# A change to a kernel

A Trainium2 kernel in raw Bass. Each change is traced through the code before it is run; then its result is given, and at the end why.

## The inputs

From the reference program:

~~~python
kernel_name = 'mk_seq_postln_d1_jaxref_r4_80aa3b'
~~~

The reference program's inputs, by name, type and shape:

~~~text
L0_attn_x: float32 [8, 512, 256]
L0_attn_ln1_w: float32 [256]
L0_attn_ln1_b: float32 [256]
L0_attn_Wqk: float32 [64, 256]
L0_attn_bqk: float32 [64]
L0_attn_Wv: float32 [512, 256]
L0_attn_bv: float32 [512]
L0_attn_Wg: float32 [512, 256]
L0_attn_bg: float32 [512]
L0_attn_Wo: float32 [256, 512]
L0_attn_bo: float32 [256]
L0_attn_ln2_w: float32 [256]
L0_attn_ln2_b: float32 [256]
L0_attn_gamma: float32 [4, 64]
L0_attn_beta: float32 [4, 64]
L0_attn_pos_emb: float32 [65]
L0_ffn_Wfc_s: float32 [256, 1024]
L0_ffn_bfc_s: float32 [1024]
L0_ffn_Wproj_s: float32 [1024, 256]
L0_ffn_bproj_s: float32 [256]
L0_ffn_Wr: float32 [256, 8]
L0_ffn_Wfc: float32 [8, 256, 1024]
L0_ffn_bfc: float32 [8, 1024]
L0_ffn_Wproj: float32 [8, 1024, 256]
L0_ffn_bproj: float32 [8, 256]
~~~

## The kernel

This version passes the check below. Parts that the changes do not touch are left out, as marked.

~~~python
from contextlib import ExitStack
import numpy as np
import concourse.bass as bass
from concourse import mybir
F32 = mybir.dt.float32
F32R = mybir.dt.float32r
BF16 = mybir.dt.bfloat16
I32 = mybir.dt.int32
U32 = mybir.dt.uint32
ALU = mybir.AluOpType
ACT = mybir.ActivationFunctionType
AX = mybir.AxisListType.X
P = 128
B, T, D = 8, 512, 256
N = B * T
QK = 64
E = 512
G = 64
MAX_REL = 32
HID = 1024
NE = 8
KD = D // P
KE = E // P
KH = HID // P
TT = T // P
NT = N // P
S = 512
ST = S // P
# ... lines 29 to 34 stand in the diff
ROUTED = BIG + SMALL
SLOTS = UNITS * HS
ROW = D + 2
NOWHERE = float(4 * N)
EPS = 1e-5
# ... lines 40 to 42 left out
def is_int(n):
    return isinstance(n, int)
def size(r, small):
    return HT if (r >= BIG if is_int(r) else small) else ST
def tiles(r, small):
    if r >= BIG if is_int(r) else small:
        return BIG * (ST - HT) + r * HT
    return r * ST
def need(engine, sem, n):
    if not is_int(n) or n > 0:
        engine.wait_ge(sem, n)
class Links:
    def __init__(self, engine, sem):
        self.engine, self.sem, self.base, self.k, self.loop = engine, sem, 0, 0, None
    def __call__(self, instruction):
        self.k += 1
        instruction.then_inc(self.sem, 1)
        self.engine.wait_ge(self.sem, self.base + self.k)
    def total(self):
        return self.base + self.k
    def at(self, base):
        self.base, self.k = base, 0
    def enter(self, step, first, per_step):
        if not self.loop:
            self.loop = (self.total(), per_step)
        self.at(self.loop[0] + (step - first) * per_step)
    def leave(self):
        assert self.k == self.loop[1], (self.k, self.loop)
    def end(self, steps):
        self.at(self.loop[0] + steps * self.loop[1])
        self.loop = None
def rsqrt(nc, link, y, half, v, tmp):
    link(nc.vector.tensor_single_scalar(half, v.bitcast(I32), 1, ALU.logical_shift_right))
    link(nc.vector.tensor_scalar(y.bitcast(I32), half, -1.0, RSQRT_SEED, ALU.mult, ALU.add))
    for _ in range(3):
        link(nc.vector.tensor_tensor(tmp, y, y, ALU.mult))
        link(nc.vector.scalar_tensor_tensor(tmp, tmp, -0.5, v, ALU.mult, ALU.mult))
        link(nc.vector.scalar_tensor_tensor(y, tmp, 1.5, y, ALU.add, ALU.mult))
def moments(nc, link, st, mean, var, tmp):
    part = lambda i: st[:, :, i]
    nc.vector.tensor_tensor(mean, part(1), part(4), ALU.add)
    nc.vector.tensor_tensor(tmp, part(1), part(4), ALU.subtract)
    link(nc.vector.tensor_tensor(var, part(2), part(5), ALU.add))
    nc.vector.tensor_scalar(mean, mean, 0.5, None, ALU.mult)
    nc.vector.scalar_tensor_tensor(tmp, tmp, 0.25, tmp, ALU.mult, ALU.mult)
    link(nc.vector.tensor_scalar(var, var, 1.0 / D, EPS, ALU.mult, ALU.add))
    link(nc.vector.tensor_tensor(var, var, tmp, ALU.add))
def build(nc, a, out):
    ctx = ExitStack()
    def sem(name):
        return ctx.enter_context(nc.semaphore(name))
    XHL = nc.dram_tensor("x1_parts", (B, P, 2 * KD * T), F32, kind="Internal").ap()
    X1D = nc.dram_tensor("x1_rows", (N, D), F32, kind="Internal").ap()
    XS = nc.dram_tensor("slot_rows", (SLOTS, ROW), F32, kind="Internal").ap()
    YY = nc.dram_tensor("expert_results", (2 * N, D), F32, kind="Internal").ap()
    with ctx:
        keep = lambda n, s, t: ctx.enter_context(nc.sbuf_tensor("k_" + n, s, t))
# ... lines 100 to 103 left out
        wstage = keep("wstage", [P, 2, KD * HID], F32)
        wfc1 = [keep(f"wfc1{p}", [P, KD, HID], F32R) for p in "hl"]
        wpj1 = [keep(f"wpj1{p}", [P, KH, D], F32R) for p in "hl"]
        bfc = [keep(f"bfc{i}", [P, KH], F32) for i in range(2)]
        bpj_raw = [keep(f"bpj_raw{i}", [2, D], F32) for i in range(2)]
# ... lines 109 to 113 left out
def attention(nc, a, shared):
    ident, ones2, mask2, logits = (shared[k] for k in ("ident", "ones2", "mask2", "logits"))
    wstage, wfc1, wpj1, bpj_raw, bpj = (shared[k] for k in ("wstage", "wfc1", "wpj1", "bpj_raw", "bpj"))
    row_t, row_h = shared["row_t"], shared["row_h"]
    bfc = shared["bfc"]
    XHL, X1D, XS = shared["XHL"], shared["X1D"], shared["XS"]
    with ExitStack() as ctx:
        sb = lambda n, s, t=F32: ctx.enter_context(nc.sbuf_tensor("s_" + n, s, t))
        sem = lambda n: ctx.enter_context(nc.semaphore(n))
        pair = lambda n, s: [sb(n + p, s, F32R) for p in "hl"]
# ... lines 124 to 126 left out
        bias = sb("bias", [P, G])
# ... lines 128 to 153 left out
        x1 = sb("x1", [P, TT, D])
        x1T = sb("x1T", [P, KD, T])
        x1h, x1l = pair("x1", [P, KD, T])
        st = sb("st", [P, 2 * TT, 6])
        mean = sb("mean", [P, 2 * TT])
        var, rs, tmp = sb("var", [P, 2 * TT]), sb("rs", [P, 2 * TT]), sb("tmp", [P, 2 * TT])
        half = sb("half", [P, 2 * TT], I32)
# ... lines 161 to 164 left out
        bank = [ctx.enter_context(nc.psum_tensor(f"bank{i}", [P, 512], F32)) for i in range(8)]
        ld_v0, ld_c0, ld_c1, ld_c = sem("norm_consts_loaded"), sem("bias_rows_loaded"), sem("rope_loaded"), sem("consts_loaded")
        ld_w = [sem(f"{n}_loaded") for n in ("wv", "wqk", "wg", "wo")]
# ... lines 168 to 184 left out
        x1_view = X1D.rearrange("(b t p) d -> b p t d", b=B, p=P)
# ... lines 186 to 192 left out
        def steps(engine, step, last_in_loop=B - 1, end=B + 2):
# ... lines 194 to 203 left out
        def _(sp):
# ... lines 205 to 220 left out
            for h in range(2):
                sp.dma_start(bias[h * G:(h + 1) * G, :], skew).then_inc(ld_c, 16)
            def step(b):
                main, ahead, o, last = stages(b)
# ... lines 225 to 228 left out
                if last:
                    sp.wait_ge(x1_rd, c + 1)
                    sp.dma_start(bidx(x1_view, c), x1[:, :, :]).then_inc(x1_st, 16)
# ... lines 232 to 246 left out
                if is_int(b) and b == 0:
                    sp.wait_ge(wl_rd, 4)
                    sp.dma_start(wstage[:, :, :], a["wall"][NE]).then_inc(ld_s, 16)
            steps(sp, step, B - 2)
            sp.wait_ge(x1_st, 16 * B)
            sp.wait_ge(sh_st, 32 * B)
# ... lines 253 to 273 left out
        def _(act):
            copy = lambda o, i: nc.scalar.activation(o, i, ACT.Copy)
            def weights_hi(n):
                act.wait_ge(ld_w[n], 16)
                copy(weights[n][0][:], raws[n]).then_inc(wh_rd, 1)
            def x_transposed(b):
                for c in range(KD):
                    act.wait_ge(xT_mm, 2 * b + c + 1)
                    nc.scalar.activation(xT[:, c, :], bank[(7, 0)[c]][:, :], ACT.Identity, scale=vec[:, L1W + c:L1W + c + 1],
                                         bias=vec[:, L1B + c:L1B + c + 1]).then_inc(xT_ev, 1)
# ... lines 284 to 286 left out
            def step(b):
                main, ahead, o, last = stages(b)
# ... lines 289 to 292 left out
                if not is_int(b) or b >= 3:
                    act.wait_ge(lg_mm, b - 2)
                    copy(logits[:, bass.ds((b - 3) * TT, TT), :], bank[7][:, :].rearrange("p (t n) -> p t n", t=TT)[:, :, 0:NE]).then_inc(lg_ev, 1)
                if main:
                    for s in range(2):
                        act.wait_ge(q_mm, 2 * b + s + 1)
                        need(act, qkr_rd, 2 * (b - 1) + s + 1)
                        nc.scalar.activation(qk[:, s, :], bank[4 + s][:, :], ACT.Silu,
                                             bias=vec[:, BQK + s:BQK + s + 1]).then_inc(q_ev, 1)
                    act.wait_ge(kT_mm, b + 1)
                    copy(kT[:, :, :].rearrange("p t n -> p (t n)"), bank[4][:, :]).then_inc(kT_ev, 1)
                    for m in range(KE):
                        act.wait_ge(g_mm, 4 * b + m + 1)
                        nc.scalar.activation(u[:, m, :], bank[m][:, :], ACT.Silu,
                                             bias=vec[:, BG + m:BG + m + 1]).then_inc(g_ev, 1)
                    act.wait_ge(kv_mm, b + 1)
                    nc.scalar.activation(kv[QK:P, :], bank[6][QK:P, :], ACT.Copy, scale=1.0 / T).then_inc(kv_ev, 1)
# ... lines 310 to 335 left out
        def _(dve):
            link = Links(dve, dve_own)
            tt = nc.vector.tensor_tensor
            stt = nc.vector.scalar_tensor_tensor
            def norm(o, i, k):
                return nc.vector.tensor_scalar(o, i, mean[:, k:k + 1], rs[:, k:k + 1], ALU.subtract, ALU.mult)
            def rstd(lo, hi):
                moments(nc, link, st[:, lo:hi, :], mean[:, lo:hi], var[:, lo:hi], tmp[:, lo:hi])
                rsqrt(nc, link, rs[:, lo:hi], half[:, lo:hi], var[:, lo:hi], tmp[:, lo:hi])
            def stats(tiles, k, wait=None):
                for t, ap in enumerate(tiles):
                    if wait:
                        wait(t)
                    last = nc.vector.bn_stats(st[:, k + t, :], ap)
                link(last)
            def x_normed(b):
                need(dve, xT_mm, 2 * b)
                for t in range(TT):
                    last = norm(xn[:, t, :], x_in[:, t, :], t)
                last.then_inc(xn_ready, 1)
            def xT_rest(b):
                for c in range(KD):
                    dve.wait_ge(xTh_rd, 2 * b + c + 1)
                    tt(xTl[:, c, :], xT[:, c, :], xTh[:, c, :].bitcast(F32), ALU.subtract).then_inc(xTl_rd, 1)
            def two_rows(dst, src, n, before=0):
# ... lines 361 to 364 left out
                stt(dst, row_h[:, 0:n].bitcast(F32), mask2[:, 0:1], row_t[:, 0:n], ALU.mult, ALU.add).then_inc(tab_rd, 1)
            def step(b):
                main, ahead, o, last = stages(b)
                c = b - 2
                if last:
# ... lines 370 to 372 left out
                    tt(z[:, :, :], z[:, :, :], x_res[:, :, :], ALU.add).then_inc(res_used, 1)
# ... lines 374 to 385 left out
                if main:
# ... lines 387 to 394 left out
                    stt(heads[:, 1, :], qkr[:, 1, :], vec[:, GK + 1:GK + 2], heads[:, 1, :], ALU.mult, ALU.add).then_inc(heads_rd, 1)
                    stt(heads[:, 0, :], qkr[:, 1, :], vec[:, GQ + 1:GQ + 2], heads[:, 0, :], ALU.mult, ALU.add).then_inc(heads_rd, 1)
# ... lines 397 to 420 left out
                def x1_rest():
                    for k in range(KD):
                        dve.wait_ge(x1h_rd, 2 * c + k + 1)
                        tt(x1l[:, k, :], x1T[:, k, :], x1h[:, k, :].bitcast(F32), ALU.subtract).then_inc(x1l_rd, 1)
                def rest(m):
                    dve.wait_ge(uh_rd, 4 * b + m + 1)
                    tt(ul[:, m, :], u[:, m, :], uh[:, m, :].bitcast(F32), ALU.subtract).then_inc(ul_rd, 1)
                if main:
                    for m in range(KE):
                        dve.wait_ge(u_mm, 4 * b + m + 1)
                        tt(u[:, m, :], u[:, m, :], bank[1 + m][:, :], ALU.mult).then_inc(u_ml, 1)
# ... lines 432 to 442 left out
            def weights_lo(n):
                dve.wait_ge(wh_rd, n + 1)
                tt(weights[n][1][:], raws[n], weights[n][0][:].bitcast(F32), ALU.subtract).then_inc(wl_rd, 1)
# ... lines 446 to 463 left out
            tt(wrl[:, :, :], wr[:, :, :], wrh[:, :, :].bitcast(F32), ALU.subtract).then_inc(tab_rd, 1)
# ... lines 465 to 474 left out
        def _(pe):
# ... lines 476 to 480 left out
            def transposes(src, banks, done):
                for c in range(KD):
                    for t in range(TT):
                        last = tr(bank[banks[c]][:, t * P:(t + 1) * P], src[:, t, c * P:(c + 1) * P], ident[:, :])
                    last.then_inc(done, 1)
            def step(b):
                main, ahead, o, last = stages(b)
                c = b - 2
                at = lambda n: is_int(b) and b == n
# ... lines 490 to 535 left out
                if main:
# ... lines 537 to 547 left out
                    for m in range(KE):
                        pe.wait_ge(v_ev, 4 * b + m + 1)
                        rows = slice(m * P, (m + 1) * P)
# ... lines 551 to 571 left out
                if main:
                    pe.wait_ge(kv_ev, b + 1)
                    for m in range(KE):
                        if m < 3:
                            pe.wait_ge(g_ev, 4 * b + m + 2)
                        elif last:
                            pe.wait_ge(x1T_ev, 2 * c + 1)
                        rows = slice(m * P, (m + 1) * P)
                        out = bank[1 + m]
                        mm(out[:, :], kv[QK:P, rows], heads[QK:P, 0, :], start=True, stop=False)
                        for t in range(TT):
                            cols = slice(t * P, (t + 1) * P)
                            last_i = mm(out[:, cols], v[:, t, rows], att[:, t, :], start=False, stop=t == TT - 1)
                        last_i.then_inc(u_mm, 1)
                if last:
                    if at(2):
# ... lines 588 to 591 left out
                    if at(B):
                        pe.wait_ge(o_ev, 4 * B)
                    if at(B + 1):
                        pe.wait_ge(lg_ev, c)
                    for k in range(KD):
                        last_i = three(bank[7][0:NE, :], wrh[:, k, :], wrl[:, k, :], x1h[:, k, :], x1l[:, k, :], k == 0, k == KD - 1)
                    last_i.then_inc(lt_mm, 1)
            pe.wait_ge(ld_v0, 32)
            pe.wait_ge(xn_ready, 1)
            transposes(xn, (7, 0), xT_mm)
# ... lines 602 to 608 stand in the diff
    ident, ones2, mask2, logits = (shared[k] for k in ("ident", "ones2", "mask2", "logits"))
    wstage, wfc1, wpj1, bfc, bpj_raw, bpj = (shared[k] for k in ("wstage", "wfc1", "wpj1", "bfc", "bpj_raw", "bpj"))
    row_t, row_h = shared["row_t"], shared["row_h"]
    XHL, X1D, XS, YY = (shared[k] for k in ("XHL", "X1D", "XS", "YY"))
    with ExitStack() as ctx:
        sb = lambda n, s, t=F32: ctx.enter_context(nc.sbuf_tensor("s_" + n, s, t))
        sem = lambda n: ctx.enter_context(nc.semaphore(n))
        wfc = [[sb(f"wfc0{p}", [P, KD, HID], F32R) for p in "hl"], wfc1]
        wpj = [[sb(f"wpj0{p}", [P, KH, D], F32R) for p in "hl"], wpj1]
        rows = sb("rows", [P, NT, ROW])
        acc = sb("acc", [P, NT, D])
        xh = [sb(f"blk_xh{i}", [P, KD, S], F32R) for i in range(2)]
        xl = [sb(f"blk_xl{i}", [P, KD, S], F32R) for i in range(2)]
        xb = sb("xb", [P, ST, ROW])
# ... lines 623 to 626 left out
        y = sb("y", [P, ST, D])
        dest = [sb(f"dest{i}", [P, ST], I32) for i in range(2)]
        gate = [sb(f"gate{i}", [P, ST]) for i in range(2)]
        PAIRS = NT * ROW // (2 * TT * D)
        pairs = [rows[:, :, :].rearrange("p t n -> p (t n)")[:, i * 2 * TT * D:(i + 1) * 2 * TT * D] for i in range(PAIRS)]
        rt = [y[:, i, :].rearrange("p (e t) -> p e t", e=NE) for i in range(4)]
        choice = [xb[:, i, 0:NE * NT].rearrange("p (e t) -> p e t", e=NE) for i in range(2)]
        both = sb("both", [P, NE * NT], BF16)
        cnt = sb("cnt", [P, 8, NT])
        small_t = sb("small", [P, max(NE * MOST, BIG * NE)])
        n_big, n_small, start_big, start_small = (sb(n, [P, NE]) for n in ("n_big", "n_small", "start_big", "start_small"))
        pos = [sb(f"pos{i}", [P, NT], I32) for i in range(2)]
        owner_f = sb("owner_f", [P, ROUTED])
        owner = sb("owner", [P, ROUTED], I32)
# ... lines 641 to 643 left out
        st = sb("mst", [P, 2 * TT, 6])
        m_now, r_now, var, tmp = (sb(n, [P, 2 * TT]) for n in ("m_now", "r_now", "mvar", "mtmp"))
        half = sb("mhalf", [P, 2 * TT], I32)
        mean, rs = sb("mmean", [P, NT]), sb("mrs", [P, NT])
# ... lines 648 to 653 stand in the diff
        w_rd, bpj_rd = [sem(f"expert_{n}_split") for n in ("fc", "pj")], sem("expert_bias_split")
        fc_mm, h_ev, hh_rd, hl_rd, pj_mm = (sem(n) for n in ("fc_product", "h_ready", "hh_ready", "hl_ready", "proj_product"))
        t_mm, xh_rd, xl_rd = sem("slots_transposed"), sem("slots_hi_ready"), sem("slots_lo_ready")
        y_ev, y_out = sem("y_evacuated"), sem("results_scattered")
        cum_rd, tri_rd, st_rd = sem("counts_read"), sem("masks_ready"), sem("statistics_ready")
        meta_rd = sem("slots_meta_ready")
        acc_rd = sem("acc_ready")
# ... lines 661 to 663 left out
        dve_own = sem("vector_own2")
        tot_rd, o_rd, o_out = sem("totals_ready"), sem("out_ready"), sem("out_stored")
        yy_rd = sem("pairs_summed")
        block = ctx.enter_context(nc.Block())
        x1_view = X1D.rearrange("(t p) d -> p t d", p=P)
        xs_view = (XS[0:BIG * S, :].rearrange("(r t p) w -> r p t w", t=ST, p=P),
                   XS[BIG * S:, :].rearrange("(r t p) w -> r p t w", t=HT, p=P))
# ... lines 671 to 697 stand in the diff
                src = XHL[bass.ds(n, 1)].rearrange("b p (q n) -> (b p) q n", q=2)
                for q, dst in enumerate((xh, xl)):
                    sp.dma_start(dst[i][:, :, :].bitcast(F32).rearrange("p k n -> p (k n)"), src[:, q, :]).then_inc(ld_xT[i], 16)
            parts(0, 0)
            sp.dma_start(cst[:, :], a["route"]).then_inc(ld_c, 16)
# ... lines 703 to 709 stand in the diff
            sp.wait_ge(own_rd, 1)
            def expert(r, i, small=False):
                e = sp.value_load(owner[0:1, bass.ds(r, 1)], min_val=0, max_val=NE - 1)
                w = a["wall"][bass.ds(e, 1)].rearrange("e p a n -> (e p) a n")
                for c in range(2):
                    need(sp, w_rd[c], r * 4)
                    sp.dma_start(wstage[:, c, :], w[:, c, :]).then_inc(ld_w[c], 16)
                    if c == 0:
                        if is_int(r) and r == 0:
                            for k in range(2):
                                sp.wait_ge(sent[k], 16 * NT)
                        need(sp, t_mm, r * 2)
                        need(sp, meta_rd, r)
# ... lines 723 to 729 stand in the diff
            expert(1, 1)
            for first, rounds, small in ((2, (BIG - 3) // 2, False), (BIG + 1, (SMALL - 3) // 2, True)):
                with sp.Fori(0, rounds) as m:
                    for i in range(2):
# ... lines 734 to 739 stand in the diff
                sp.dma_start(pairs[i][:, k * TT * D:(k + 1) * TT * D].rearrange("p (t d) -> p t d", t=TT), src).then_inc(ld_y[i], 16)
            for i in range(PAIRS):
                for k in range(2):
                    results(i, i, k)
            with sp.Fori(1, B // PAIRS) as m:
                for i in range(PAIRS):
                    before = (m - 1) * PAIRS + i
                    sp.wait_ge(yy_rd, before + 1)
                    results(m * PAIRS + i, i, 1)
                    sp.wait_ge(o_rd, (before + 1) * TT)
                    results(m * PAIRS + i, i, 0)
            sp.wait_ge(o_out, 16 * B)
        @block.gpsimd
        def _(pool):
            for k in range(2):
# ... lines 755 to 759 left out
                nc.gpsimd.tensor_scalar(rows[:, :, D], cst[:, TOK:TOK + NT], 1.0, float(k * N), ALU.mult, ALU.add)
                nc.gpsimd.tensor_scalar(rows[:, :, D + 1], cnt[:, 4 + k, :], 1.0, 0.0, ALU.mult, ALU.add).then_inc(rows_rd, 1)
                pool.wait_ge(rows_rd, k + 1)
                for t in range(NT):
                    pool.indirect_dma_start(XS, bass.IndirectOffsetOnAxis(pos[k][:, t:t + 1].bitcast(U32), 0),
                                            rows[:, t, :], None).then_inc(sent[k], 16)
            def scatter(r, i):
                for t in range(size(r, False)):
                    pool.wait_ge(y_ev, tiles(r, False) + t + 1)
                    pool.indirect_dma_start(YY, bass.IndirectOffsetOnAxis(dest[i][:, t:t + 1].bitcast(U32), 0), y[:, t, :], None,
# ... lines 770 to 776 stand in the diff
                    cols = slice(q * n, (q + 1) * n)
                    nc.gpsimd.tensor_scalar(w[:, cols], wstage[:, c, cols], 1.0, 0.0, ALU.mult, ALU.add).then_inc(whi_rd[c], 1)
            for r in range(ROUTED):
                if pool_splits(r + 2, False):
# ... lines 781 to 784 left out
            with pool.Fori(0, B // PAIRS) as m:
                for i in range(PAIRS):
                    pool.wait_ge(ld_y[i], m * 32 + 32)
                    nc.gpsimd.tensor_tensor(pairs[i][:, 0:TT * D], pairs[i][:, 0:TT * D], pairs[i][:, TT * D:], ALU.add).then_inc(yy_rd, 1)
# ... lines 789 to 801 stand in the diff
                    if kind == "T":
                        act.wait_ge(t_mm, r_next * 2 + j + 1)
# ... lines 804 to 836 stand in the diff
            tt, ts, stt, red = nc.vector.tensor_tensor, nc.vector.tensor_scalar, nc.vector.scalar_tensor_tensor, nc.vector.tensor_reduce
            per_expert = lambda ap: ap.rearrange("p (e t) -> p e t", e=1).to_broadcast([P, NE, NT])
            per_token = lambda ap: ap.rearrange("p (e t) -> p e t", t=1).to_broadcast([P, NE, NT])
            over_experts = lambda ap: ap.rearrange("p e t -> p t e")
            def shifted_logits():
                link(red(cnt[:, 0, :], logits[:, :, :], AX, ALU.max))
                tt(rt[0][:, :, :], logits[:, :, :].rearrange("p t e -> p e t"), per_expert(cnt[:, 0, :]), ALU.subtract).then_inc(d_rd, 1)
            def probabilities():
# ... lines 845 to 847 left out
                link(tt(rt[0][:, :, :], rt[1][:, :, :], per_expert(cnt[:, 1, :]), ALU.mult))
            def choose(k):
                link(red(cnt[:, 2 + k, :], over_experts(rt[0][:, :, :]), AX, ALU.max))
                link(tt(rt[2][:, :, :], rt[0][:, :, :], per_expert(cnt[:, 2 + k, :]), ALU.is_equal))
                link(tt(rt[2][:, :, :], rt[2][:, :, :], per_token(cst[:, KEY:KEY + NE]), ALU.mult))
                link(red(cnt[:, 6, :], over_experts(rt[2][:, :, :]), AX, ALU.max))
                link(tt(choice[k][:, :, :], rt[2][:, :, :], per_expert(cnt[:, 6, :]), ALU.is_equal))
                if k == 0:
                    link(stt(rt[0][:, :, :], choice[0][:, :, :], -2.0, rt[0][:, :, :], ALU.mult, ALU.add))
            def gates():
                tt(both[:, :], choice[0][:, :, :].rearrange("p e t -> p (e t)"), choice[1][:, :, :].rearrange("p e t -> p (e t)"),
                   ALU.add).then_inc(both_rd, 1)
                link(tt(cnt[:, 7, :], cnt[:, 2, :], cnt[:, 3, :], ALU.add))
                link(nc.vector.reciprocal(cnt[:, 7, :], cnt[:, 7, :]))
                for k in range(2):
                    last = tt(cnt[:, 4 + k, :], cnt[:, 2 + k, :], cnt[:, 7, :], ALU.mult)
                link(last)
# ... lines 865 to 872 left out
            def starts():
# ... lines 874 to 876 left out
                total = rt[2][:, :, NT - 1]
# ... lines 878 to 881 left out
                for n, first in ((n_big, start_big), (n_small, start_small)):
                    link(tt(over, n[:, :].rearrange("p (e k) -> p e k", e=1).to_broadcast([P, NE, NE]), before, ALU.mult))
                    link(red(first[:, :], over, AX, ALU.add))
                    if n is n_big:
# ... lines 886 to 889 left out
                        link(stt(n_small[:, :], n[:, :], -2.0, n_small[:, :], ALU.mult, ALU.add))
            def slots():
                link(tt(rt[2][:, :, :], rt[2][:, :, :], rt[1][:, :, :], ALU.subtract))
                link(tt(rt[2][:, :, :], rt[2][:, :, :], rt[3][:, :, :], ALU.add))
                link(stt(rt[1][:, :, :], per_token(n_big[:, :]), -float(S), rt[2][:, :, :], ALU.mult, ALU.add))
                link(ts(rt[3][:, :, :], rt[1][:, :, :], 0.0, None, ALU.is_ge))
                link(stt(rt[1][:, :, :], per_token(start_small[:, :]), float(HS), rt[1][:, :, :], ALU.mult, ALU.add))
                link(stt(rt[2][:, :, :], per_token(start_big[:, :]), float(S), rt[2][:, :, :], ALU.mult, ALU.add))
                link(ts(rt[1][:, :, :], rt[1][:, :, :], 1.0, float(BIG * S), ALU.mult, ALU.add))
                link(tt(rt[1][:, :, :], rt[1][:, :, :], rt[2][:, :, :], ALU.subtract))
                link(tt(rt[1][:, :, :], rt[1][:, :, :], rt[3][:, :, :], ALU.mult))
                link(tt(rt[2][:, :, :], rt[2][:, :, :], rt[1][:, :, :], ALU.add))
                for k in range(2):
                    link(tt(rt[k][:, :, :], choice[k][:, :, :], rt[2][:, :, :], ALU.mult))
                for k in range(2):
                    last = red(cnt[:, 6 + k, :], over_experts(rt[k][:, :, :]), AX, ALU.add)
                link(last)
                for k in range(2):
                    last = nc.vector.tensor_copy(pos[k][:, :], cnt[:, 6 + k, :])
                link(last)
            def owners():
                for k, (lo, n, first) in enumerate(((0, BIG, start_big), (BIG, SMALL, start_small))):
                    cmp = small_t[:, 0:n * NE].rearrange("p (r e) -> p r e", e=NE)
                    link(tt(cmp, cst[:, BLOCK:BLOCK + n].rearrange("p (r k) -> p r k", k=1).to_broadcast([P, n, NE]),
                            first[:, :].rearrange("p (r k) -> p r k", r=1).to_broadcast([P, n, NE]), ALU.is_ge))
                    link(red(owner_f[:, lo:lo + n], cmp, AX, ALU.add))
                ts(owner[:, :], owner_f[:, :], -1.0, None, ALU.add).then_inc(own_rd, 1)
            def split_piece(r, i, piece, small):
                c, q = piece // 4, piece % 4
# ... lines 919 to 925 stand in the diff
                    dve.wait_ge(whi_rd[c], (r - BIG - 1) * 4 + q + 1)
                else:
# ... lines 928 to 938 stand in the diff
                link(ts(row_t[:, 0:D], row_t[:, 0:D], mask2[:, 1:2], None, ALU.mult))
                stt(bpj[i][:, :], row_h[:, 0:D].bitcast(F32), mask2[:, 0:1], row_t[:, 0:D], ALU.mult, ALU.add).then_inc(bpj_rd, 1)
# ... lines 941 to 946 stand in the diff
                    if kind == "T":
                        cols = slice(0, size(r_next, small) * P)
                        dve.wait_ge(xh_rd, r_next * 2 + j + 1)
                        tt(xl[1 - i][:, j, cols], fcb[(bank0 + k) % 4][:, cols], xh[1 - i][:, j, cols].bitcast(F32), ALU.subtract).then_inc(xl_rd, 1)
                        continue
                    dve.wait_ge(hh_rd, n * KH + j + 1)
# ... lines 953 to 966 stand in the diff
                    slots_meta(r_next, 1 - i, small)
            dve.wait_ge(ld_c, 32)
            nc.vector.tensor_copy(trib[:, :, :], tri[:, :, :]).then_inc(tri_rd, 1)
            def counted(n, *args, **kw):
                if is_int(n):
                    if link.loop:
# ... lines 973 to 1018 stand in the diff
                    if is_int(n) and n == 1:
                        pe.wait_ge(cum_rd, 1)
                for t in range(ST if r is None else size(r, small)):
                    o = yb[i][t // 2][:, t % 2 * D:t % 2 * D + D]
                    cols = slice(t * P, (t + 1) * P)
                    if j == 0:
                        mm(o, ones2[:, :], bpj[w][:, :], start=t % 2 == 0, stop=False, skip_group_check=True)
                    hs = (hh[j % RING], hl[j % RING], hh[j % RING])
                    for p, ws in enumerate((1, 0, 0)):
                        last = mm(o, hs[p][:, cols], wpj[w][ws][:, j, :], start=False,
# ... lines 1029 to 1035 stand in the diff
                    if k >= 4:
                        okind, oj = plan[k - 4]
                        if okind == "fc":
                            pe.wait_ge(h_ev, n * KH + oj + 1)
                        else:
                            pe.wait_ge(xl_rd, r_next * 2 + oj + 1)
                    elif not first:
                        okind, oj = before[k - 4]
                        if okind == "fc":
                            pe.wait_ge(h_ev, (n - 1) * KH + oj + 1)
# ... lines 1046 to 1048 left out
                    if kind == "T":
                        if j == 0:
                            pe.wait_ge(ld_xb, r_next * 16 + 16)
                        for t in range(size(r_next, small)):
                            last = nc.tensor.transpose(b[:, t * P:(t + 1) * P], xb[:, t, j * P:(j + 1) * P], ident[:, :])
                        last.then_inc(t_mm, 1)
# ... lines 1055 to 1062 stand in the diff
                    cols = slice(0, P * (ST if r is None else size(r, small)))
                    for c in range(KD):
                        for p, (ws, xs) in enumerate(((0, xl), (1, xh), (0, xh))):
                            last = mm(b[:, cols], wfc[w][ws][:, c, rows_], xs[i][:, c, cols], start=c == 0 and p == 0,
                                      stop=c == KD - 1 and p == 2)
                    last.then_inc(fc_mm, 1)
# ... lines 1069 to 1075 stand in the diff
                if first:
                    pe.wait_ge(both_rd, 1)
                    pe.wait_ge(tri_rd, 1)
                    c = yb[1][0]
                    mm(c[:, 0:NE * NT], trib[:, 0, :], both[:, :], start=True, stop=True)
# ... lines 1081 to 1087 stand in the diff
BEFORE = FULL + MOST
BLOCK = BEFORE + NE * NE
TOK = BLOCK + BIG
GO_ON = TOK + NT
def constants():
# ... lines 1093 to 1096 left out
    route[:, BLOCK:BLOCK + BIG] = np.arange(BIG)
# ... lines 1098 to 1100 left out
    half = QK // 2
    freq = np.float32(10000.0) ** (-np.arange(half, dtype=np.float32) / np.float32(half))
# ... lines 1103 to 1109 left out
def layout(i):
    f = {k: np.asarray(v) for k, v in i.items()}
    A, F = "L0_attn_", "L0_ffn_"
# ... lines 1113 to 1120 left out
    rows = np.zeros((2, 2, E), np.float32)
# ... lines 1122 to 1126 left out
    wall = np.stack([np.stack([chunks(a).reshape(P, -1), chunks(b).reshape(P, -1)], 1)
                     for a, b in [*zip(f[F + "Wfc"], f[F + "Wproj"]), (f[F + "Wfc_s"], f[F + "Wproj_s"])]])
    bfc = np.concatenate([f[F + "bfc"], f[F + "bfc_s"][None]]).reshape(NE + 1, KH, P).transpose(0, 2, 1)
    bproj = np.repeat(np.concatenate([f[F + "bproj"], f[F + "bproj_s"][None]])[:, None, :], 2, 1)
# ... lines 1131 to 1144 left out
~~~

## The check

Each version is built for the chip and then run in the instruction-level simulator with its race detector on. The run must end, and the outputs must be finite and agree with the reference within bounds. A version can fail by a data race, a semaphore race, a deadlock, NaN or inf, wrong values, a read of memory that it has not written, or a refusal by the build. The simulator fills memory that was never written with NaN and refuses most reads of bytes that still belong to an earlier tile.

## Change 1, to the kernel above

~~~diff
--- before.py
+++ after.py
@@ -29,6 +29,7 @@
 HS = S // 2
 HT = HS // P
 SHARED = N // S
+FIRST = SHARED - 2
 UNITS = (2 * N - NE) // HS + NE
 BIG = (UNITS - NE) // 2
 SMALL = UNITS - 2 * BIG
@@ -602,7 +603,6 @@
             pe.wait_ge(tab_rd, 2)
             steps(pe, step, end=B + 3)
 STEP_LINKS = 34
-PAIR_LINKS = 15
 SMALL_LINKS = 3
 BLOCK_LINKS = 11
 def experts(nc, a, out, shared):
@@ -648,6 +648,7 @@
         fcb = [ctx.enter_context(nc.psum_tensor(f"fc_bank{i}", [P, 512], F32)) for i in range(4)]
         yb = [[ctx.enter_context(nc.psum_tensor(f"y_bank{i}{k}", [P, 512], F32)) for k in range(2)] for i in range(2)]
         ld_c, ld_rows, ld_xT = sem("route_consts_loaded"), sem("rows_loaded"), [sem(f"parts_loaded{i}") for i in range(2)]
+        ld_acc = sem("acc_loaded")
         ld_w = [sem(f"expert_{n}_loaded") for n in ("fc", "pj")]
         ld_b, ld_xb, ld_y = [sem(f"expert_biases_loaded{i}") for i in range(2)], sem("slots_loaded"), [sem(f"results_loaded{i}") for i in range(PAIRS)]
         whi_rd = [sem(f"expert_{n}_hi_ready") for n in ("fc", "pj")]
@@ -671,27 +672,36 @@
         yy_view = YY.rearrange("(k t p) d -> k p t d", k=2, p=P)
         out_view = out.rearrange("(b t p) d -> b p t d", b=B, p=P)
         PLAIN = [("fc", j) for j in range(KH)]
+        LATE = range(FIRST + ROUTED, SHARED + ROUTED)
         WITH_T = PLAIN[0:3] + [("T", 0)] + PLAIN[3:5] + [("T", 1)] + PLAIN[5:8]
+        def buffer(n, i, r):
+            return i if r is not None else 0 if late(n) else 1
+        def late(n):
+            return is_int(n) and n in LATE
         def pool_splits(r, small):
-            return BIG < r < ROUTED if is_int(r) else small
+            return BIG < r <= ROUTED if is_int(r) else small
+        n = LATE[-1]
+        SUMS = {(n, 0): (0, "sum"), (n, 1): (0, "statistics"), (n, 3): (0, "rstd"), (n, 5): (1, "sum"), (n, 6): (1, "statistics")}
+        NORMS = {(n, 5): (0, 1)}
         def order(blocks_fn, engine):
             blocks_fn(0, 0, PLAIN, 0)
             blocks_fn(1, 1, PLAIN, 0)
-            with engine.Fori(0, SHARED // 2 - 2) as m:
+            with engine.Fori(0, FIRST // 2 - 2) as m:
                 for i in range(2):
                     blocks_fn(m * 2 + 2 + i, i, PLAIN, 0)
-            blocks_fn(SHARED - 2, 0, PLAIN, 0)
-            blocks_fn(SHARED - 1, 1, WITH_T, 0, r_next=0)
-            blocks_fn(SHARED, 0, WITH_T, 2, r=0, r_next=1)
-            blocks_fn(SHARED + 1, 1, WITH_T, 0, r=1, r_next=2)
+            blocks_fn(FIRST - 2, 0, PLAIN, 0)
+            blocks_fn(FIRST - 1, 1, WITH_T, 0, r_next=0)
+            blocks_fn(FIRST, 0, WITH_T, 2, r=0, r_next=1)
+            blocks_fn(FIRST + 1, 1, WITH_T, 0, r=1, r_next=2)
             for first, rounds, small in ((2, (BIG - 3) // 2, False), (BIG + 1, (SMALL - 3) // 2, True)):
                 with engine.Fori(0, rounds) as m:
                     for i in range(2):
                         r = m * 2 + first + i
-                        blocks_fn(r + SHARED, i, WITH_T, 2 * (1 - i), r=r, r_next=r + 1, small=small)
+                        blocks_fn(r + FIRST, i, WITH_T, 2 * (1 - i), r=r, r_next=r + 1, small=small)
                 for r in (first + 2 * rounds, first + 2 * rounds + 1):
-                    more = r < ROUTED - 1
-                    blocks_fn(r + SHARED, r % 2, WITH_T if more else PLAIN, 2 * (1 - r % 2), r=r, r_next=r + 1 if more else None)
+                    blocks_fn(r + FIRST, r % 2, WITH_T if r < ROUTED - 1 else PLAIN, 2 * (1 - r % 2), r=r, r_next=r + 1)
+            for n in LATE:
+                blocks_fn(n, n % 2, PLAIN, 0)
         @block.sync
         def _(sp):
             def parts(n, i):
@@ -703,7 +713,8 @@
             sp.dma_start(tri[:, :, :], a["tri"]).then_inc(ld_c, 16)
             parts(1, 1)
             sp.dma_start(rows[:, :, 0:D], x1_view).then_inc(ld_rows, 16)
-            with sp.Fori(1, SHARED // 2) as m:
+            sp.dma_start(acc[:, FIRST * ST:, :], x1_view[:, FIRST * ST:, :]).then_inc(ld_acc, 16)
+            with sp.Fori(1, FIRST // 2) as m:
                 for i in range(2):
                     sp.wait_ge(fc_mm, (m * 2 + i - 1) * KH)
                     parts(m * 2 + i, i)
@@ -723,7 +734,7 @@
                         nt = size(r, small)
                         src = xs_view[0][bass.ds(r, 1)] if nt == ST else xs_view[1][bass.ds(r - BIG, 1)]
                         sp.dma_start(xb[:, 0:nt, :], src.rearrange("r p t w -> (r p) t w")).then_inc(ld_xb, 16)
-                sp.wait_ge(h_ev, (r + SHARED - 1) * KH)
+                sp.wait_ge(h_ev, (r + FIRST - 1) * KH)
                 sp.dma_start(bfc[i][:, :], a["bfc"][bass.ds(e, 1)].rearrange("e p n -> (e p) n")).then_inc(ld_b[i], 16)
                 sp.dma_start(bpj_raw[i][:, :], a["bproj"][bass.ds(e, 1)].rearrange("e p n -> (e p) n")).then_inc(ld_b[i], 16)
             expert(0, 0)
@@ -734,6 +745,15 @@
                         expert(m * 2 + first + i, i, small)
                 for r in (first + 2 * rounds, first + 2 * rounds + 1):
                     expert(r, r % 2)
+            for c in range(2):
+                sp.wait_ge(w_rd[c], ROUTED * 4)
+                sp.dma_start(wstage[:, c, :], a["wall"][NE][:, c, :]).then_inc(ld_w[c], 16)
+            sp.wait_ge(h_ev, LATE[0] * KH - KH)
+            sp.dma_start(bfc[0][:, :], a["bfc"][NE]).then_inc(ld_b[0], 16)
+            sp.dma_start(bpj_raw[0][:, :], a["bproj"][NE]).then_inc(ld_b[0], 16)
+            for n in LATE:
+                sp.wait_ge(fc_mm, (n - 1) * KH)
+                parts(n - ROUTED, n % 2)
             sp.wait_ge(y_out, 16 * UNITS * HT)
             def results(b, i, k):
                 src = yy_view[k].rearrange("p (b t) d -> b p t d", t=TT)[bass.ds(b, 1)].rearrange("b p t d -> (b p) t d")
@@ -770,7 +790,7 @@
                                             bounds_check=2 * N - 1, oob_is_err=False).then_inc(y_out, 16)
             def weights_hi(r, c):
                 pool.wait_ge(ld_w[c], r * 16 + 16)
-                pool.wait_ge((fc_mm, pj_mm)[c], (r + SHARED - 1) * KH)
+                pool.wait_ge((fc_mm, pj_mm)[c], (r + FIRST - 1) * KH)
                 w = (wfc, wpj)[c][r % 2][0][:].rearrange("p k n -> p (k n)")
                 n = KD * HID // 4
                 for q in range(4):
@@ -789,13 +809,14 @@
         @block.scalar
         def _(act):
             def y_results(r, i, small=False):
-                act.wait_ge(pj_mm, (r + SHARED + 1) * KH)
+                act.wait_ge(pj_mm, (r + FIRST + 1) * KH)
                 act.wait_ge(meta_rd, r + 1)
                 need(act, y_out, tiles(r, small) * 16)
                 for t in range(size(r, small)):
                     nc.scalar.activation(y[:, t, :], yb[i][t // 2][:, t % 2 * D:t % 2 * D + D], ACT.Copy,
                                          scale=gate[i][:, t:t + 1]).then_inc(y_ev, 1)
             def tokens(n, i, plan, bank0, r=None, r_next=None, small=False):
+                w = buffer(n, i, r)
                 for k, (kind, j) in enumerate(plan):
                     b = fcb[(bank0 + k) % 4]
                     cols = slice(0, P * (ST if r is None else size(r, small)))
@@ -804,33 +825,37 @@
                         cols = slice(0, size(r_next, small) * P)
                         nc.scalar.activation(xh[1 - i][:, j, cols], b[:, cols], ACT.Copy).then_inc(xh_rd, 1)
                         continue
-                    if j == 0 and r is not None:
-                        act.wait_ge(ld_b[i], (r - i) * 16 + 32)
+                    if j == 0 and (r is not None or late(n)):
+                        act.wait_ge(ld_b[w], ((ROUTED if late(n) else r) - w) * 16 + 32)
                     act.wait_ge(fc_mm, n * KH + j + 1)
                     need(act, hl_rd, n * KH + j - 1)
                     nc.scalar.activation(h[j % 2][:, cols], b[:, cols], ACT.Gelu_apprx_tanh,
-                                         bias=bfc[1 if r is None else i][:, j:j + 1]).then_inc(h_ev, 1)
+                                         bias=bfc[w][:, j:j + 1]).then_inc(h_ev, 1)
                     act.wait_ge(h_ev, n * KH + j + 1)
                     need(act, pj_mm, n * KH + j + 1 - RING)
                     nc.scalar.activation(hh[j % RING][:, cols], h[j % 2][:, cols], ACT.Copy).then_inc(hh_rd, 1)
                     if is_int(n) and n == 0 and j == 0:
                         act.wait_ge(d_rd, 1)
                         nc.scalar.activation(rt[1][:, :, :], rt[0][:, :, :], ACT.Exp).then_inc(e_rd, 1)
+                    if j == 2 and is_int(n) and n == LATE[0]:
+                        y_results(ROUTED - 1, 1 - i)
                     if j == 2 and r is not None and not (is_int(r) and r == 0):
                         y_results(r - 1, 1 - i, small)
+                    if is_int(n) and (n, j) in NORMS:
+                        for b in NORMS[n, j]:
+                            normed(b)
+            def normed(b):
+                act.wait_ge(st_rd, b // 2 + 1)
+                for t in range(TT):
+                    at = b * TT + t
+                    nc.scalar.activation(acc[:, at, :], pairs[b % PAIRS][:, t * D:(t + 1) * D],
+                                         ACT.Identity, scale=rs[:, at:at + 1], bias=mean[:, at:at + 1]).then_inc(o_rd, 1)
+                act.wait_ge(o_rd, b * TT + TT)
+                act.dma_start(out_view[b], acc[:, b * TT:(b + 1) * TT, :]).then_inc(o_out, 16)
             order(tokens, act)
-            y_results(ROUTED - 1, (ROUTED - 1) % 2)
-            with act.Fori(0, B // PAIRS) as m:
-                for i in range(PAIRS):
-                    b = m * PAIRS + i
-                    act.wait_ge(st_rd, m * (PAIRS // 2) + i // 2 + 1)
-                    for t in range(TT):
-                        at = bass.ds(b * TT + t, 1)
-                        nc.scalar.activation(acc[:, at, :].rearrange("p o d -> p (o d)"), pairs[i][:, t * D:(t + 1) * D],
-                                             ACT.Identity, scale=rs[:, at], bias=mean[:, at]).then_inc(o_rd, 1)
-                    act.wait_ge(o_rd, b * TT + TT)
-                    act.dma_start(out_view[bass.ds(b, 1)].rearrange("b p t d -> (b p) t d"),
-                                  acc[:, bass.ds(b * TT, TT), :]).then_inc(o_out, 16)
+            for b in range(B):
+                if all(b not in rows_ for rows_ in NORMS.values()):
+                    normed(b)
         @block.vector
         def _(dve):
             link = Links(dve, dve_own)
@@ -919,7 +944,7 @@
                 n = KD * HID // 4
                 if q == 0:
                     dve.wait_ge(ld_w[c], r * 16 + 16)
-                    dve.wait_ge((fc_mm, pj_mm)[c], (r + SHARED - 1) * KH)
+                    dve.wait_ge((fc_mm, pj_mm)[c], (r + FIRST - 1) * KH)
                 w = [p[:].rearrange("p k n -> p (k n)")[:, q * n:(q + 1) * n] for p in (wfc, wpj)[c][i]]
                 src = wstage[:, c, q * n:(q + 1) * n]
                 if pool_splits(r, small):
@@ -928,11 +953,12 @@
                     link(nc.vector.tensor_copy(w[0], src))
                 tt(w[1], src, w[0].bitcast(F32), ALU.subtract).then_inc(w_rd[c], 1)
             def slots_meta(r, i, small):
-                dve.wait_ge(ld_xb, r * 16 + 16)
-                need(dve, y_out, tiles(r - 1, small) * 16)
                 nt = size(r, small)
-                nc.vector.tensor_copy(dest[i][:, 0:nt], xb[:, 0:nt, D])
-                nc.vector.tensor_copy(gate[i][:, 0:nt], xb[:, 0:nt, D + 1]).then_inc(meta_rd, 1)
+                if not late(r + FIRST):
+                    dve.wait_ge(ld_xb, r * 16 + 16)
+                    need(dve, y_out, tiles(r - 1, small) * 16)
+                    nc.vector.tensor_copy(dest[i][:, 0:nt], xb[:, 0:nt, D])
+                    nc.vector.tensor_copy(gate[i][:, 0:nt], xb[:, 0:nt, D + 1]).then_inc(meta_rd, 1)
                 dve.wait_ge(ld_b[i], (r - i) * 16 + 32)
                 link(nc.vector.tensor_copy(row_h[:, 0:D], bpj_raw[i][:, :]))
                 link(tt(row_t[:, 0:D], bpj_raw[i][:, :], row_h[:, 0:D].bitcast(F32), ALU.subtract))
@@ -941,6 +967,37 @@
             beside = {(0, 0): lambda: (shifted_logits(), probabilities()), (0, 1): lambda: choose(0),
                       (0, 2): lambda: choose(1), (0, 3): gates,
                       (1, 0): counts, (1, 2): starts, (1, 3): slots, (1, 4): owners}
+            def shared_result(n, i):
+                dve.wait_ge(pj_mm, (n + 1) * KH)
+                if late(n):
+                    dve.wait_ge(ld_acc, 16)
+                for t in range(ST):
+                    tok = bass.ds((n - ROUTED if late(n) else n) * ST + t, 1)
+                    x1 = acc[:, tok, :] if late(n) else rows[:, tok, 0:D]
+                    tt(acc[:, tok, :].rearrange("p o d -> p (o d)"), yb[i][t // 2][:, t % 2 * D:t % 2 * D + D],
+                       x1.rearrange("p o d -> p (o d)"), ALU.add).then_inc(acc_rd, 1)
+            def total(pair, piece):
+                for k in range(2):
+                    b = pair * 2 + k
+                    sums = pairs[b % PAIRS]
+                    if piece == "sum":
+                        dve.wait_ge(yy_rd, b + 1)
+                        if b * TT >= FIRST * ST:
+                            dve.wait_ge(acc_rd, b * TT + TT)
+                        tt(sums[:, 0:TT * D], sums[:, 0:TT * D], acc[:, b * TT:(b + 1) * TT, :].rearrange("p t d -> p (t d)"),
+                           ALU.add).then_inc(tot_rd, 1)
+                    if piece == "statistics":
+                        dve.wait_ge(tot_rd, b + 1)
+                        for t in range(TT):
+                            last = nc.vector.bn_stats(st[:, k * TT + t, :], sums[:, t * D:(t + 1) * D])
+                if piece == "statistics":
+                    link(last)
+                if piece == "rstd":
+                    moments(nc, link, st[:, :, :], m_now[:, :], var[:, :], tmp[:, :])
+                    rsqrt(nc, link, r_now[:, :], half[:, :], var[:, :], tmp[:, :])
+                    now = slice(pair * 2 * TT, (pair + 1) * 2 * TT)
+                    nc.vector.tensor_copy(rs[:, now], r_now[:, :])
+                    stt(mean[:, now], m_now[:, :], -1.0, r_now[:, :], ALU.mult, ALU.mult).then_inc(st_rd, 1)
             def tokens(n, i, plan, bank0, r=None, r_next=None, small=False):
                 for k, (kind, j) in enumerate(plan):
                     cols = slice(0, P * (ST if r is None else size(r, small)))
@@ -953,14 +1010,12 @@
                     tt(hl[j % RING][:, cols], h[j % 2][:, cols], hh[j % RING][:, cols].bitcast(F32), ALU.subtract).then_inc(hl_rd, 1)
                     if is_int(n) and (n, j) in beside:
                         beside[n, j]()
-                    if j == 2 and (r is None or (is_int(r) and r == 0)) and not (is_int(n) and n == 0):
-                        dve.wait_ge(pj_mm, n * KH)
+                    if j == 2 and (r is None or (is_int(r) and r == 0)) and not (is_int(n) and n in (0, LATE[0])):
                         if is_int(n) and n == 1:
                             dve.wait_ge(ld_rows, 16)
-                        for t in range(ST):
-                            tok = bass.ds((n - 1) * ST + t, 1)
-                            tt(acc[:, tok, :].rearrange("p o d -> p (o d)"), yb[1 - i][t // 2][:, t % 2 * D:t % 2 * D + D],
-                               rows[:, tok, 0:D].rearrange("p o d -> p (o d)"), ALU.add).then_inc(acc_rd, 1)
+                        shared_result(n - 1, 1 - i)
+                    if is_int(n) and (n, j) in SUMS:
+                        total(*SUMS[n, j])
                     if r_next is not None:
                         split_piece(r_next, 1 - i, j, small)
                 if r_next is not None:
@@ -973,46 +1028,32 @@
                         link.end(loop_steps.pop(0))
                     tokens(n, *args, **kw)
                 else:
-                    first = 2 if kw.get("r") is None else SHARED + (BIG + 1 if kw["small"] else 2)
+                    first = 2 if kw.get("r") is None else FIRST + (BIG + 1 if kw["small"] else 2)
                     link.enter(n, first, 0 if kw.get("r") is None else SMALL_LINKS if kw["small"] else BLOCK_LINKS)
                     tokens(n, *args, **kw)
                     link.leave()
-            loop_steps = [SHARED - 4, BIG - 3, SMALL - 3]
+            loop_steps = [FIRST - 4, BIG - 3, SMALL - 3]
             order(counted, dve)
-            def total(pair, i):
-                for k in range(2):
-                    b = pair * 2 + k
-                    dve.wait_ge(yy_rd, b + 1)
-                    both_rows = pairs[i + k][:, 0:TT * D]
-                    tt(both_rows, both_rows, acc[:, bass.ds(b * TT, TT), :].rearrange("p t d -> p (t d)"), ALU.add).then_inc(tot_rd, 1)
-                for k in range(2):
-                    dve.wait_ge(tot_rd, pair * 2 + k + 1)
-                    for t in range(TT):
-                        last = nc.vector.bn_stats(st[:, k * TT + t, :], pairs[i + k][:, t * D:(t + 1) * D])
-                link(last)
-                moments(nc, link, st[:, :, :], m_now[:, :], var[:, :], tmp[:, :])
-                rsqrt(nc, link, r_now[:, :], half[:, :], var[:, :], tmp[:, :])
-                now = bass.ds(pair * 2 * TT, 2 * TT)
-                nc.vector.tensor_copy(rs[:, now], r_now[:, :])
-                stt(mean[:, now], m_now[:, :], -1.0, r_now[:, :], ALU.mult, ALU.mult).then_inc(st_rd, 1)
-                dve.wait_ge(st_rd, pair + 1)
-            with dve.Fori(0, B // PAIRS) as m:
-                for i in range(0, PAIRS, 2):
-                    pair = m * (PAIRS // 2) + i // 2
-                    link.enter(pair, 0, PAIR_LINKS)
-                    total(pair, i)
-                    link.leave()
+            beside_sums = list(SUMS.values())
+            pieces = [(pair, piece) for pair in range(B // 2) for piece in ("sum", "statistics", "rstd")]
+            assert beside_sums == pieces[:len(beside_sums)]
+            shared_result(LATE[-1], LATE[-1] % 2)
+            for piece in pieces[len(beside_sums):]:
+                total(*piece)
         @block.tensor
         def _(pe):
             mm = nc.tensor.matmul
             def project(n, i, j, r, small):
-                w = 1 if r is None else i
+                w = buffer(n, i, r)
                 pe.wait_ge(hl_rd, n * KH + j + 1)
                 if j == 0:
-                    if r is not None:
-                        pe.wait_ge(bpj_rd, r + 1)
-                        pe.wait_ge(w_rd[1], (r + 1) * 4)
-                    if r is None or (is_int(r) and r < 2):
+                    if r is not None or late(n):
+                        e = ROUTED if late(n) else r
+                        pe.wait_ge(bpj_rd, e + 1)
+                        pe.wait_ge(w_rd[1], (e + 1) * 4)
+                    if late(n):
+                        pe.wait_ge(y_ev, tiles(n - FIRST - 1, False))
+                    elif r is None or (is_int(r) and r < 2):
                         need(pe, acc_rd, (n - 1) * ST)
                     else:
                         pe.wait_ge(y_ev, tiles(r - 1, small))
@@ -1029,7 +1070,7 @@
                                   stop=j == KH - 1 and p == 2, skip_group_check=True)
                 last.then_inc(pj_mm, 1)
             def tokens(n, i, plan, bank0, r=None, r_next=None, small=False):
-                w = 1 if r is None else i
+                w = buffer(n, i, r)
                 first = is_int(n) and n == 0
                 before = PLAIN if r is None else WITH_T
                 for k, (kind, j) in enumerate(plan):
@@ -1055,8 +1096,10 @@
                         continue
                     if j == 0:
                         if r is None:
-                            pe.wait_ge(ld_xT[i], (n - i) * 16 + 32)
-                        else:
+                            pe.wait_ge(ld_xT[i], ((n - ROUTED if late(n) else n) - i) * 16 + 32)
+                        if late(n):
+                            pe.wait_ge(w_rd[0], (ROUTED + 1) * 4)
+                        if r is not None:
                             pe.wait_ge(xl_rd, r * 2 + 2)
                             pe.wait_ge(w_rd[0], (r + 1) * 4)
                     rows_ = slice(j * P, (j + 1) * P)
@@ -1069,7 +1112,9 @@
                     if j >= 2:
                         project(n, i, j - 2, r, small)
                     elif not first:
-                        if r is None:
+                        if is_int(n) and n == LATE[0]:
+                            project(n - 1, 1 - i, KH - 2 + j, ROUTED - 1, small)
+                        elif r is None:
                             project(n - 1, 1 - i, KH - 2 + j, None, small)
                         else:
                             project(n - 1, 1 - i, KH - 2 + j, None if is_int(r) and r == 0 else r - 1, small)
@@ -1081,7 +1126,7 @@
                     mm(c[:, NE * NT:], trib[:, 1, :], both[:, :], start=True, stop=True).then_inc(cum_mm, 1)
             order(tokens, pe)
             for j in (KH - 2, KH - 1):
-                project(SHARED + ROUTED - 1, (ROUTED - 1) % 2, j, ROUTED - 1, False)
+                project(LATE[-1], LATE[-1] % 2, j, None, False)
 KEY = 0
 MOST = N // HS
 FULL = KEY + NE
~~~

### Trace

1. The hunks in order.
 - Constants: `FIRST = SHARED - 2`; `PAIR_LINKS` goes; semaphore `ld_acc` arrives.
 - Schedule: `LATE`, `buffer`, `late`, a wider `pool_splits`, `SUMS`, `NORMS` and a new `order`. Two shared blocks move behind the routed ones.
 - SP: `acc[:, FIRST*ST:]` is preloaded, the first parts loop shortens, parts 6 and 7 are loaded later, and the shared weights and biases are loaded a second time.
 - SP, Pool, ACT and DVE: `SHARED` becomes `FIRST` in waits. ACT gets `normed`. DVE gets `shared_result` and a piecewise `total`. PE gets late cases in `project` and `tokens`.

2. Numbers. N=4096, S=512, HS=256, HT=2, SHARED=8, FIRST=6. UNITS = 31+8 = 39, BIG=15, SMALL=9, ROUTED=24. `LATE` is 30, 31. Blocks 0..5 are early shared, and r=0..23 are blocks 6..29. The first loop is one round (n=2,3); the others run r=2..13 and r=16..21, with 14, 15 and 22, 23 unrolled. PAIRS = 8256//2048 = 4.

3. Do the link counters still balance? `loop_steps` is 2, 12, 6, the trips above. A big block links 8 copies plus 3 = 11; a small one 3. Block 29 comes after the small loop, and `link.end` was called at n=28. The `total` pieces run only with integers outside loops, so `PAIR_LINKS` is not needed.

4. Is the second load of shared weights ordered? SP waits `w_rd[c] >= 96`, all pieces of r=0..23, then fills `wstage`. Block 29 has `r_next=24`: `split_piece(24, 0, j)` waits `ld_w` >= 400 and fc/pj >= 29*8 = 232, so block 28, the last user of buffer 0, is finished. `pool_splits(24)` is now true. Pool reaches it at r=22 (22+2), so `whi_rd` climbs 32 (r=16..23) plus 4, while DVE waits (24-15-1)*4+q+1 = 33..36. They match. At r=23, `pool_splits(25)` is false.

5. Can Pool deadlock there? If `weights_hi(24,1)` precedes `scatter(22)` (lines 781-784 are left out), it needs pj_mm 232, issued at block 29 j=0,1. PE's next wait, `y_ev` >= tiles(22)=74, comes from r=21, evacuated in block 28. ACT's `y_results(22)` needs `y_out` 74*16, scatters through r=21. No arrow leads back to `scatter(22)`.

6. Biases. SP waits `h_ev >= 232`, so block 28 (r=22, `bfc[0]`) is done. `ld_b[0]` reaches 13*32 = 416, and ACT's late wait is 24*16+32 = 416. `slots_meta(24,0,False)` skips the slot part because `late(30)`, so `dest` and `meta_rd` are untouched, and builds `bpj[0]`, raising `bpj_rd` to 25. `project` waits 25 and `w_rd[1]` 100. `buffer` gives 0 for n=30 and for n=31 alike, which is right since entry 24 lies in buffer 0.

7. Parts. Early loads put 3*32 = 96 on each `ld_xT`; `parts(6,0)` and `parts(7,1)` bring 128. PE waits (6-0)*16+32 = 128 and (7-1)*16+32 = 128. SP waits fc_mm 232 for `xh[0]` (last reader block 28) and 240 for `xh[1]` (block 29). Block 29's plan is `PLAIN`, so no T piece writes `xh[0]` then.

8. PSUM banks. Block 28 starts at `fcb` 2 and takes ten entries, ending at 3; block 29 starts at 0 with eight; blocks 30, 31 start at 0. `before` is `WITH_T` for block 29 and `PLAIN` for block 30, both matching. `yb[0]` at n=30 waits `y_ev` >= tiles(23) = 76, through r=22. `yb[1]` at n=31 waits tiles(24) = 78, through r=23, evacuated by `y_results(ROUTED - 1, 1 - i)` at block 30 j=2. The last products of block 29 use `ROUTED - 1`, hence two tiles and buffer 1. DVE's read of `yb[0]` at block 31 waits pj_mm 248, while PE writes `yb[1]`.

9. Early boundary. At n=6 DVE stores block 5, so `acc_rd` is 24. PE at r=0 waits 20, at r=1 waits 24. Expert 1 overwrites buffer 1 only after fc/pj >= 6*8 = 48, `bfc[1]` after h_ev 48: the early blocks are over. n=30 is excluded from the shared result, so routed block 29 is not added.

10. Is `acc` for tokns 24..31 (tile indices) written before it is read? SP loads it with `ld_acc`; `shared_result` waits `ld_acc` 16 and adds in place. Early results touch only 0..23. The reason for the copy shows here: `rows` is refilled as `pairs` after `y_out` reaches 78*16, which can now happen before block 31. The early readers of `rows` ended at n=6, and `sent` was awaited in `expert(0)`, so that reuse is ordered.

11. Sums inside block 31. DVE at j=0 waits `yy_rd` 1, 2; this goes back through Pool, SP, `scatter(23)` and ACT's block 30, none needing block 31. At j=5 it waits 3, 4, the first Pool trip, with no `o_rd` in it. ACT at j=5 waits `st_rd` 1, issued by DVE at j=3, needing `hh` through j=3, `yy_rd` 2 and `pj_mm` 248, which PE raises in block 31 at j=1. No cycle.

12. The tail. `pieces[5:]` starts with (1,"rstd"). Loads for b=4..7 wait `yy_rd` and `o_rd` 4..16, from `normed(0..3)`; `normed(2)` needs `st_rd` 2, that very piece. Pair 3 waits `acc_rd` 28 and 32; the total is 24+4+4 = 32. `acc` is overwritten by `normed` only after `st_rd`, so after the sum read it, and the store waits `o_rd`.

13. Removed `dve.wait_ge(st_rd, pair + 1)`: does the next pair overwrite `m_now` or `r_now` early? The next `moments` follows `link(last)` of the next statistics, or for pair 1 many of block 31's instructions; the Trainium skill says VectorE's queue is strict FIFO, and that link waits on an instruction issued after the `stt`. For pair 1, statistics at j=6 follow at least the pair 0 chain, with sums and `tot_rd` waits between. Statistics read sums after their `tot_rd` wait, and `moments` reads `st` after the link. Closed.

14. Build matters: `rs[:, at:at+1]` is a [P,1] operand, `out_view[b]` matches `acc`'s slice, the assertion on pieces holds, and Python's late closures resolve at call time. No SBUF tensor is added, and one semaphore is.

15. Weighing: no fault was found. The riskiest access is the refill of `rows` as `pairs` beside late blocks; `x1 = acc[:, tok, :] if late(n)` with its `ld_acc` wait closes it. The residue is lines left out, chiefly Pool's loop. A pass is forecast.

Verdict before the run: it passes the check (chance of passing: 84 in 100).

### Result

The version failed with a data race.

~~~text
RaceCondition: Single-core race (core 0)
READ(k_wfc1h) without proper synchronization with prior op WRITE(k_wfc1h) which is DVE instruction #1354, but this READ is only synchronized with DVE instructions through #1351.
Prior Instruction I-5711 : DVE TensorCopy wait:S[fc_product]>=160 out=[dt.float32r@k_wfc1h_set:[[2048, 128], [1, 512]]] in=[dt.float32@k_wstage_set:[[4096, 128], [1, 512]]]  update:S[vector_own2]++1
Current Instruction I-5713 : DVE TensorTensor wait:S[vector_own2]>=104 out=[dt.float32r@k_wfc1l_set:[[2048, 128], [1, 512]]] in=[dt.float32@k_wstage_set:[[4096, 128], [1, 512]], dt.float32@k_wfc1h_set:[[2048, 128], [1, 512]]] op=AluOpType.subtract  update:S[expert_fc_split]++1
~~~

## Trying a fix

The READ of `k_wfc1h` waits for 104 on `vector_own2`, before its writer is known done. That writer waits `fc_product` 160 = (15+6-1)*8: it is the first copy of r=15, in block 20, just after the big loop. Blocks 5 to 7 give 33 links and the loop 12*11 = 132, so the wait must exceed 165. With 2 steps instead of 12, 104 = 48+33+22+1 leaves 48 for blocks 0 and 1. The pop is thus one entry behind. The change leaves the shared loop one round; `Fori` likely hands out an integer there, so `link.enter` is skipped and its 2 stays in `loop_steps`. The small loop would then take 12 for 6. A repair must tie each count to its own loop; keying by links per step does so either way.

~~~diff
--- before.py
+++ after.py
@@ -1026,5 +1026,5 @@
                 if is_int(n):
                     if link.loop:
-                        link.end(loop_steps.pop(0))
+                        link.end(loop_steps[link.loop[1]])
                     tokens(n, *args, **kw)
                 else:
@@ -1033,5 +1033,5 @@
                     tokens(n, *args, **kw)
                     link.leave()
-            loop_steps = [FIRST - 4, BIG - 3, SMALL - 3]
+            loop_steps = {0: FIRST - 4, BLOCK_LINKS: BIG - 3, SMALL_LINKS: SMALL - 3}
             order(counted, dve)
             beside_sums = list(SUMS.values())
~~~

Block 20's first link now waits 48+33+132+1 = 214, and the small loop ends with 6*3 = 18 links. The keys 0, 11 and 3 are distinct, so the lookup holds whether or not the one-round loop enters `link`. No instruction, semaphore or space is added. The remaining risk is a second fault in the late blocks or the tail, which the run never reached; the counts checked there agree. Chance of passing: 85 in 100.

The patched version passed the check.

The pass bears out the miscounted loop length and, indirectly, the integer index that the cause called only likely: the lookup gives other counts than `pop(0)` only if the one-round loop never entered `link`. Looking the length up by links per step cures the fault: after the big loop, in the small loop and after it, the `vector_own2` waits again cover the instructions that they were written for. It restores only the order that `link` was meant to give. Storing the step count in `link.enter` would do as well. The patched version was not run on a chip.

## Why change 1 failed

Rule: the Trainium skill says that the DRAIN between Vector operations does not make a same-engine read-after-write safe, and that a semaphore between the two, or one intervening Vector operation, removed the stale reads it measured. A wait on a semaphore orders the pair only when its count includes the writer or an increment ordered after it. Before the change the first shared loop had two rounds, so it entered `link` and consumed its own entry. In the failing version the small loop gains 18, leaving later links 92 low, including those of `rsqrt` on eight columns. Such short chains can read stale on a chip; whether the reported 512-column pair would is unclear.

The trace in hindsight. Step 3 failed: "`loop_steps` is 2, 12, 6, the trips above." It checked the list against the trip counts but assumed that every Fori reaches the `else` branch of `counted`. A pop happens only under `if link.loop`, and only a non-integer `n` sets it. Step 2 had already written "The first loop is one round". That a one-trip Fori yields an integer is builder behaviour, not printed, but the printed code left the question open, and a positional `pop(0)` made the answer decisive.

Step 13 closed the removed `st_rd` wait partly on "that link waits on an instruction issued after the `stt`". With counters 92 low that wait is already met, so this ground fell away; the next pair's `tot_rd` waits, on sums issued after the `stt`, still keep `m_now` and `r_now` from being overwritten early. What did not hold in the failing version is the step's "`moments` reads `st` after the link" as an ordering. For pairs 0, 2 and 3 no other wait covers the last `bn_stats`; for pair 1 the `pj_mm` wait of `shared_result(LATE[-1], ...)` still does, since it needs the `hl` of j=7, issued after that `bn_stats`. In the patched version the link covers it again. The recounted 400, 232, 416 and 128 stand.

To carry over. When a change cuts a loop to one trip, check whether the builder still gives a symbolic index, and whether bookkeeping consumed in loop order, such as `loop_steps.pop(0)`, shifts if that loop is never entered.
